# A change to a kernel

A Trainium2 kernel in raw Bass. Each change is traced through the code before it is run; then its result is given, and at the end why.

## The inputs

From the reference program:

~~~python
kernel_name = 'mk_adj_resnorm_d2_adj_r2_647bff'
_drawn_inputs = setup_inputs
def setup_inputs(seed: int=0):
    np.random.seed(seed)
    _w = jnp.asarray
    def _rec_inputs():
        import jax
        import jax.numpy as jnp
        _gk = jax.random.key(seed)
        x = -0.0002928 + 1 * jax.random.normal(jax.random.fold_in(_gk, 1), (2048, 512), jnp.float32)
        _w = (1.0 + jnp.arange(2048, dtype=jnp.float32)) ** (-0.5)
        _w = _w / _w.mean()
        _pij = jnp.clip(0.0078125 * _w[:, None] * _w[None, :], 0.0, 1.0)
        _a = jax.random.uniform(jax.random.fold_in(_gk, 2), (2048, 2048)) < _pij
        _af = _a.astype(jnp.float32)
        adj = _af
        return (x, adj)
    x, adj = _rec_inputs()
    def _L0_gnn_setup():
        import jax, jax.numpy as jnp
        import numpy as np
        N = 2048
        D_IN = 512
        H = 16
        DH = D_IN // H
        ALPHA = 0.2
        MASK_VAL = -65500.0
        key = jax.random.key(seed)
        ks = jax.random.split(key, 7)
        x = jax.random.normal(ks[0], (N, D_IN), dtype=jnp.float32)
        adj = jax.random.randint(ks[1], (N, N), 0, 2).astype(jnp.float32)
        s = 1.0 / np.sqrt(D_IN)
        W_seq = jax.random.normal(ks[2], (D_IN, D_IN), dtype=jnp.float32) * s
        a1 = jax.random.normal(ks[3], (DH,), dtype=jnp.float32) / np.sqrt(DH)
        a2 = jax.random.normal(ks[4], (DH,), dtype=jnp.float32) / np.sqrt(DH)
        W_out = jax.random.normal(ks[5], (D_IN, D_IN), dtype=jnp.float32) * s
        b_out = jax.random.normal(ks[6], (D_IN,), dtype=jnp.float32) * 0.01
        return {'x': x, 'adj': adj, 'W_seq': W_seq, 'a1': a1, 'a2': a2, 'W_out': W_out, 'b_out': b_out}
    _L0_gnn_all = _L0_gnn_setup()
    _L0_gnn_in = {k: v for k, v in _L0_gnn_all.items() if k in ('W_seq', 'a1', 'a2', 'W_out', 'b_out')}
    del _L0_gnn_all
    def _L1_gnn_setup():
        import jax, jax.numpy as jnp
        import numpy as np
        N = 4096
        D = 512
        def adjacent_mat(adj):
            adj = adj + jnp.eye(adj.shape[0], dtype=adj.dtype)
            deg = jnp.sum(adj, axis=1)
            dinv = jnp.where(deg > 0, deg ** (-0.5), 0.0).astype(adj.dtype)
            return dinv[:, None] * adj * dinv[None, :]
        key = jax.random.key(seed)
        k1, k2 = jax.random.split(key)
        x = jax.random.normal(k1, (N, D), dtype=jnp.float32)
        Coefficient2 = 1e-08 * jnp.ones((N, N), dtype=jnp.float32)
        A = jax.random.uniform(k2, (N, N), dtype=jnp.float32)
        return {'x': x, 'Coefficient2': Coefficient2, 'A': A}
    _L1_gnn_all = _L1_gnn_setup()
    _L1_gnn_in = {k: v for k, v in _L1_gnn_all.items() if k in ()}
    del _L1_gnn_all
    return {'x': x, 'adj': adj, 'L0_gnn_W_seq': _L0_gnn_in['W_seq'], 'L0_gnn_a1': _L0_gnn_in['a1'], 'L0_gnn_a2': _L0_gnn_in['a2'], 'L0_gnn_W_out': _L0_gnn_in['W_out'], 'L0_gnn_b_out': _L0_gnn_in['b_out']}
def setup_inputs(seed=0):
    import zlib
    import numpy as np
    out = dict(_drawn_inputs(seed))
    spreads = {}
    factors = {}
    for name, (base, spread) in spreads.items():
        noise = np.random.default_rng([zlib.crc32(name.encode()), seed]).standard_normal(out[name].shape)
        drawn = base * np.exp(spread * noise) if base else spread * noise
        out[name] = jnp.asarray(drawn.astype(out[name].dtype))
    for name, factor in factors.items():
        out[name] = (out[name] * factor).astype(out[name].dtype)
    return out
~~~

## The kernel

This version passes the check below. Parts that the changes do not touch are left out, as marked.

~~~python
import numpy as np
import concourse.bass as bass
from concourse import mybir
from contextlib import ExitStack
def gat_then_normalised_adjacency(nc, x, adj, w_seq, a1, a2, w_out, b_out, out, s1_rows, nonempty_row):
    f32, bf16, f16 = mybir.dt.float32, mybir.dt.bfloat16, mybir.dt.float16
    ALU, ACT, AX = mybir.AluOpType, mybir.ActivationFunctionType, mybir.AxisListType
    P = 128
    N, D = x.shape
    NT = N // P
    H = 16
    DH = D // H
    DV = DH + 1
    KC = D // P
# ... lines 15 to 17 left out
    SPLIT = 2.0 ** 11
    UNSPLIT = 1.0 / SPLIT
    TOP = 2.0 ** 14
    XS = 2.0 ** 9
    ZS = 2.0 ** 4
# ... lines 23 to 31 left out
    assert (2 * NV) % NZ == 0 and (2 * NT) % NG == 0
    ctx = ExitStack()
    with ctx:
        def sb(name, shape, dt):
            return ctx.enter_context(nc.sbuf_tensor(name, shape, dt))
        def sem(name):
            return ctx.enter_context(nc.semaphore(name))
        MT = sb("MT", [P, NT, N], bf16)
        SEQ = sb("SEQ", [P, NT, H, DV], f32)
        X1 = SEQ[:, :, :, :].rearrange("p t h d -> p t (h d)")
        RG = sb("RG", [P, 8192], f32)
# ... lines 43 to 45 left out
        RZ = sb("RZ", [P, 8192], f32)
# ... lines 47 to 56 left out
        hT, xr, vv, ee = wk[:, 0], wk[:, 1], wk[:, 2], wk[:, 3]
        wk2 = RZ[:, 6144:8192].rearrange("p (b u d) -> p b u d", b=2, u=2)
        rr, v2x = wk2[:, 0], wk2[:, 1]
        PNB = 2 * NT * 6 * DV
        RP = sb("RP", [P, 3 * NT * P], f32)
        assert PNB // 2 + NT * 5 * DV <= 3 * NT * P
        PN = RP[:, 0:PNB // 2].bitcast(f16).rearrange("p (u t c d) -> p u t c d", u=2, t=NT, c=6)
        o = PNB // 2
        T = RP[:, o:o + NT * 2 * DV].rearrange("p (t e d) -> p t e d", t=NT, e=2)
# ... lines 66 to 69 left out
        APN = RP[:, 0:2 * NT * P].rearrange("p (u t i) -> p u t i", u=2, t=NT)
        S2P = RP[:, 2 * NT * P:3 * NT * P].bitcast(bf16).rearrange("p (u t i) -> p u t i", u=2, t=NT)
        W5 = sb("W5", [P, 4, D], f32)
        WAtmp = W5[:, :, :].rearrange("p k (h d) -> p (k h) d", d=DH)
        BB = W5[:, 0, :]
        HC = W5[:, 2:4, :]
        s1T = W5[0:H, :, :].rearrange("p k d -> p (k d)")
# ... lines 77 to 86 stand in the diff
        red = sb("red", [P, 2, H], f32)
        KB = sb("KB", [P, 2, NT], f32)
        RS = sb("RS", [P, 2], f32)
        ROW = sb("ROW", [P, NT], f32)
        EMP = sb("EMP", [P, NT], f32)
        DINV = sb("DINV", [P, NT], f32)
        DSX = sb("DSX", [P, NT], f32)
        DSZ = sb("DSZ", [P, NT], f32)
        DSL = sb("DSL", [P, NT], f32)
        NEr = sb("NEr", [NT, P], bf16)
        RD = sb("RD", [P, NT], f32)
        AV = sb("AV", [P, 2, DH], f32)
        WA = sb("WA", [P, KC, 2 * H], f32)
        bst = sb("bst", [P, 2, 6], f32)
        mv = sb("mv", [P, 2, 2], f32)
        vps = sb("vps", [P, 2], f32)
        rstd = sb("rstd", [P, 2], f32)
        mhalf = sb("mhalf", [P, NT], f32)
        RMAX = bass.bass_isa.ReduceOp.max
        pb = [ctx.enter_context(nc.psum_tensor(f"bank{i}", [P, 512], f32)) for i in range(8)]
        consts = sem("consts")
# ... lines 108 to 113 left out
        wa_done = sem("wa_done")
        seq_ps = sem("seq_ps")
        s_ps = sem("s_ps")
        seq_sb = sem("seq_sb")
        s_sb = sem("s_sb")
        adjb_done = sem("adjb_done")
        mask_done = sem("mask_done")
        col_ps = sem("col_ps")
        mtA_ps = sem("mtA_ps")
        mtB_ps = sem("mtB_ps")
        mtA_sb = sem("mtA_sb")
        mtB_sb = sem("mtB_sb")
# ... lines 126 to 131 stand in the diff
        s1T_sb = sem("s1T_sb")
        s1_stored = sem("s1_stored")
        texp_in = sem("texp_in")
        texp_out = sem("texp_out")
        tabs_done = sem("tabs_done")
        ne_sb = sem("ne_sb")
        ne_stored = sem("ne_stored")
        ne_in = sem("ne_in")
# ... lines 140 to 152 left out
        hc_done = sem("hc_done")
        deg_done = sem("deg_done")
        pow_done = sem("pow_done")
        row_done = sem("row_done")
        dscale = sem("dscale")
        wout_in = sem("wout_in")
        bb_in = sem("bb_in")
        xr_in = [sem(f"xr_in{u}") for u in range(2)]
# ... lines 161 to 168 stand in the diff
        v2x_done = sem("v2x_done")
        xh_done = sem("xh_done")
        xl_done = sem("xl_done")
        ap_in = [sem(f"ap_in{u}") for u in range(2)]
        s2_done = sem("s2_done")
        y_ps = sem("y_ps")
# ... lines 175 to 179 left out
        o2_ps = sem("o2_ps")
        ol_done = sem("ol_done")
        var2_done = sem("var2_done")
        rstd2_done = sem("rstd2_done")
        ov_done = sem("ov_done")
        out_ready = sem("out_ready")
        out_st = [sem(f"out_st{u}") for u in range(2)]
        class Steps:
            def __init__(self, s):
                self.s, self.n = s, 0
            def mark(self, ins):
                ins.then_inc(self.s, 1)
                self.n = self.n + 1
            def wait(self, eng):
                eng.wait_ge(self.s, self.n)
            def enter(self, i, start, per):
                self.base, self.start, self.per = self.n, start, per
                self.n = i * per + (self.base - start * per)
            def leave(self, end):
                self.n = self.base + (end - self.start) * self.per
        block = ctx.enter_context(nc.Block())
        DS = bass.ds
        def sums(b, n):
            return pb[b][:, 0:n * 4 * DV].rearrange("p (i e l d) -> p i e l d", i=n, e=2, l=2)
        @block.sync
        def _(sp):
            sp.dma_start(WS, w_seq.rearrange("(k p) d -> p k d", p=P)).then_inc(wseq_in, 16)
            for i, a in enumerate((a1, a2)):
                sp.dma_start(AV[:, i, :], a.rearrange("(o d) -> o d", o=1).broadcast_to([P, DH])).then_inc(a_in, 16)
            def load_x(t, u):
                sp.dma_start(xs[:, u, :], x[DS(t * P, P), :]).then_inc(x_in[u], 16)
            def load_adj(t, u):
                sp.dma_start(adj_f[:, u, :], adj[DS(t * P, P), :]).then_inc(adj_in[u], 16)
# ... lines 213 to 215 left out
            with sp.Fori(1, NT // 2) as p:
# ... lines 217 to 227 left out
            def load_s1(h, u):
                sp.dma_start(S1B[:, u, :], s1_rows[DS(h, 1), :].broadcast_to([P, N])).then_inc(s1b_in[u], 16)
# ... lines 230 to 233 left out
            sp.dma_start(NEB[:, :], nonempty_row.rearrange("(o n) -> o n", o=1).broadcast_to([P, N])).then_inc(ne_in, 16)
            with sp.Fori(1, H // 2) as p:
# ... lines 236 to 243 left out
            sp.dma_start(BB, b_out.rearrange("(o d) -> o d", o=1).broadcast_to([P, D])).then_inc(bb_in, 16)
            def load_xr(t, u):
                sp.dma_start(xr[:, u, :], x[DS(t * P, P), :]).then_inc(xr_in[u], 16)
            def load_ap(t, u):
                sp.dma_start(APN[:, u, :, :],
                             adj.rearrange("(t p) i -> p t i", p=P)[:, :, DS(t * P, P)]).then_inc(ap_in[u], 16)
# ... lines 250 to 256 left out
            with sp.Fori(1, NT // 2) as p:
                for u in range(2):
                    t = p * 2 + u
                    sp.wait_ge(var_done, t - 1)
                    load_xr(t, u)
            with sp.Fori(1, NT // 2) as p:
                for u in range(2):
                    t = p * 2 + u
                    sp.wait_ge(s2_done, t - 1)
                    load_ap(t, u)
            with sp.Fori(0, NT // 2) as p:
                for u in range(2):
                    t = p * 2 + u
                    sp.wait_ge(out_ready, t + 1)
                    sp.dma_start(out[DS(t * P, P), :], yw[:, u, :]).then_inc(out_st[u], 16)
            for u in range(2):
                sp.wait_ge(out_st[u], 16 * (NT // 2))
        @block.gpsimd
        def _(gp):
# ... lines 276 to 293 stand in the diff
                if not first:
                    gp.wait_ge(g_used, h * NT + (NG - NT))
                    gp.wait_ge(z_ready, h * NV - NV)
                    gp.wait_ge(g_ready, h * NT - NT)
                gp.tensor_copy(KB[:, u, :], S2[:, DS(h, 1), :].rearrange("p o t -> p (o t)")).then_inc(kb_ready, 1)
                seq_h = SEQ[:, :, DS(h, 1), :].rearrange("p t o d -> p t (o d)")
                for e, tab in enumerate((EE, FF)):
                    w = tab[:, DS(h, 1), :].rearrange("p o t -> p (o t)").unsqueeze(2).broadcast_to([P, NT, DV])
                    gp.tensor_tensor(V2[:, :, e, :], seq_h, w, ALU.mult).then_inc(v2_ready, 1)
            def combine(h, first=False):
                gp.wait_ge(bank_free, h * NB + 2 * NB)
                for e, tab in enumerate((AA, BBT)):
                    w = tab[:, DS(h, 1), :].rearrange("p o t -> p (o t)").unsqueeze(2).broadcast_to([P, NT, DV])
                    own.mark(gp.tensor_tensor(T[:, :, e, :], T[:, :, e, :], w, ALU.mult))
                own.wait(gp)
                if not first:
                    gp.wait_ge(hid_done, h)
                gp.tensor_tensor(ND[:, :, :], T[:, :, 0, :], T[:, :, 1, :], ALU.add).then_inc(comb_ready, 1)
# ... lines 312 to 317 stand in the diff
            with gp.Fori(1, H // 2 - 1) as p:
                own.enter(p, 1, own_per)
                for u in range(2):
                    prep(p * 2 + (u + 1), 1 - u)
                    combine(p * 2 + (u - 1))
                own.leave(H // 2 - 1)
            prep(H - 1, 1)
# ... lines 325 to 351 stand in the diff
                    last = mm(pb[4][:, 0:2 * H], xT[:, u, k * P:(k + 1) * P], WA[:, k, :], start=(k == 0), stop=(k == KC - 1))
                last.then_inc(s_ps, 1)
            def mask_tiles(t, u, banks_used=True):
                pe.wait_ge(adjb_done, t + 1)
                for j in range(NT):
                    last = mm(pb[7][:, j:j + 1], adj_b[:, u, j * P:(j + 1) * P], ones[:, 0:1], start=False, stop=True,
# ... lines 358 to 360 left out
                for half, (ps, evacuated, bank) in enumerate(((mtA_ps, mtA_sb, 5), (mtB_ps, mtB_sb, 6))):
                    if banks_used:
                        pe.wait_ge(evacuated, t)
                    bk = pb[bank][:, :].bitcast(bf16)
                    for jj in range(HALF):
                        j = half * HALF + jj
                        last = tr(bk[:, jj * P:(jj + 1) * P], mask_b[:, u, j * P:(j + 1) * P], idb[:, :])
                    last.then_inc(ps, 1)
# ... lines 369 to 376 stand in the diff
            x_transpose(2, 0)
            mask_tiles(1, 1)
            with pe.Fori(1, NT // 2 - 1) as p:
                for u in range(2):
                    t = p * 2 + u
                    seq_product(t, u)
                    x_transpose(t + 1, 1 - u)
                    mask_tiles(t, u)
            seq_product(NT - 2, 0)
            x_transpose(NT - 1, 1)
            mask_tiles(NT - 2, 0)
            seq_product(NT - 1, 1)
            mask_tiles(NT - 1, 1)
            pe.wait_ge(s_sb, NT)
            pe.wait_ge(seq_sb, NT)
            for t in range(NT):
                last = tr(pb[t // 4][0:H, (t % 4) * P:(t % 4 + 1) * P], S1[:, :, t], idf[:, :])
                if t % 4 == 3:
                    last.then_inc(s1T_ps, 1)
            tr(pb[4][0:NT, 0:P], EMP[:, :], idf[:, :]).then_inc(ne_ps, 1)
# ... lines 397 to 401 left out
            with pe.Fori(0, H // 2) as p:
                for u in range(2):
                    h = p * 2 + u
                    pe.wait_ge(pn_ready, h + 1)
                    for j in range(NT):
                        s = (u * NT + j) % NG
                        pe.wait_ge(g_ready, h * NT + (j + 1))
                        for i in range(NT):
# ... lines 410 to 412 left out
                            mm(pb[bank][:, c:c + 4 * DV], G[:, s, i * P:(i + 1) * P],
                               PN[:, u, j, 0:4, :].rearrange("p c d -> p (c d)"),
                               start=(j == 0 and i % IB == 0), stop=(j == NT - 1), skip_group_check=True)
                            last = mm(pb[bank][:, c + 2 * DV:c + 4 * DV], MT[:, j, i * P:(i + 1) * P],
# ... lines 417 to 420 left out
            pe.wait_ge(wout_in, 16)
            def hid_transpose(t, u):
                for k in range(KC):
                    last = tr(pb[u][:, k * P:(k + 1) * P], HC[:, u, k * P:(k + 1) * P], idf[:, :])
                last.then_inc(hT_ps, 1)
# ... lines 426 to 432 stand in the diff
            def hid_wait(t):
                pe.wait_ge(hc_done, t + 1)
            for t in range(2):
                hid_wait(t)
                hid_transpose(t, t)
# ... lines 438 to 441 left out
            with pe.Fori(1, NT // 2 - 1) as p:
# ... lines 443 to 450 left out
            def product(t, u, free, free_at, ready, moving, done, each=None):
                if free is not None:
                    pe.wait_ge(free, free_at)
                pe.wait_ge(ready, t + 1)
                for j in range(NT):
                    if each is not None:
                        pe.wait_ge(each, j + 1)
                    for l in range(2):
                        last = mm(pb[4 + 2 * u + l][:, :], S2P[:, u, j, :], moving[:, l, j, :],
                                  start=(j == 0), stop=(j == NT - 1))
                last.then_inc(done, 1)
            product(0, 0, bank_free, (H + 1) * NB, s2_done, XH, y_ps, each=xl_done)
            product(1, 1, None, 0, s2_done, XH, y_ps)
            with pe.Fori(1, NT // 2) as p:
                for u in range(2):
                    t = p * 2 + u
                    product(t, u, yv_done, t - 1, s2_done, XH, y_ps)
            product(0, 0, yv_done, NT - 1, pan_done, ZH, o2_ps, each=zl_done)
            product(1, 1, yv_done, NT, pan_done, ZH, o2_ps)
            with pe.Fori(1, NT // 2) as p:
                for u in range(2):
                    t = p * 2 + u
                    product(t, u, ov_done, t - 1, pan_done, ZH, o2_ps)
# ... lines 474 to 496 stand in the diff
            sc.wait_ge(texp_in, 1)
            A(FF, EE, ACT.Exp, scale=SLOPE).then_inc(act, 1)
            A(AA, AA, ACT.Exp, scale=1.0 - SLOPE).then_inc(act, 1)
            A(BBT, BBT, ACT.Exp, scale=SLOPE - 1.0).then_inc(act, 1)
            sc.wait_ge(act, 3)
            A(EE, EE, ACT.Exp).then_inc(texp_out, 1)
            def low_sums(h, first=False):
                sc.wait_ge(g_used, h * NT + (NT + NG))
                if not first:
                    sc.wait_ge(comb_ready, h)
                for b in range(NB):
                    n = min(IB, NT - b * IB)
                    A(T[:, b * IB:b * IB + n, :, :], sums(b, n)[:, :, :, 1, :], ACT.Copy, scale=UNSPLIT).then_inc(lo_out, 1)
            def high_operands(h, u):
                sc.wait_ge(v2_ready, h * 2 + 2)
                A(PN[:, u, :, 0:5:4, :], V2[:, :, :, :], ACT.Copy, scale=UNSPLIT).then_inc(hi_ready, 1)
            def att_head(h, u, lows=2, first=False, last=False):
                sc.wait_ge(s1b_in[u], (h - u) * 8 + 16)
                sc.wait_ge(kb_ready, h + 1)
                for j in range(NT):
                    if j in ACTZ:
                        n = ACTZ.index(j)
                        if n >= NZ:
                            sc.wait_ge(g_ready, h * NT + (ACTZ[n - NZ] + 1))
                        elif not first:
                            sc.wait_ge(g_ready, h * NT + (ACTZ[n - NZ] + 1 - NT))
                        A(Z[:, (u * NV + n) % NZ, :], S1B[:, u, :], ACT.Relu, bias=KB[:, u, j:j + 1], scale=-1.0).then_inc(z_ready, 1)
# ... lines 524 to 527 left out
            sc.wait_ge(mtA_ps, NT)
            sc.wait_ge(mtB_ps, NT)
# ... lines 530 to 532 left out
            with sc.Fori(1, H // 2 - 1) as p:
# ... lines 534 to 538 left out
            def move_hT(t, u, fresh=False):
                sc.wait_ge(hT_ps, t + 1)
                if not fresh:
                    sc.wait_ge(o_ps, t - 1)
                A(hT[:, u, :], pb[u][:, :], ACT.Copy).then_inc(hT_sb, 1)
            def copy_hid(t, u, fresh=False):
                if not fresh:
                    sc.wait_ge(hT_ps, t - 1)
# ... lines 547 to 554 stand in the diff
            sc.wait_ge(g_ready, H * NT)
            sc.wait_ge(hid_done, H)
            sc.wait_ge(g_used, H * NT + NG)
            copy_hid(0, 0, True)
            copy_hid(1, 1, True)
# ... lines 560 to 583 stand in the diff
                    sc.wait_ge(yv_done, t - 1)
                A(lw[:, u, :], pb[5 + 2 * u][:, :], ACT.Copy, scale=DSL[:, DS(t, 1)]).then_inc(yl_done, 1)
            def high_z(t, u):
                sc.wait_ge(yv_done, t + 1)
                A(ZH[:, 0, DS(t, 1), :].rearrange("p o d -> p (o d)"), yw[:, u, :], ACT.Copy, scale=UNSPLIT).then_inc(zh_done, 1)
            sc.wait_ge(xl_done, NT)
# ... lines 590 to 592 left out
            with sc.Fori(1, NT // 2) as p:
# ... lines 594 to 596 left out
            def low_o(t, u, free, free_at):
                sc.wait_ge(o2_ps, t + 1)
                sc.wait_ge(free, free_at)
                A(lw[:, u, :], pb[5 + 2 * u][:, :], ACT.Copy, scale=UNSPLIT / ZS).then_inc(ol_done, 1)
            for u in range(2):
                low_o(u, u, yv_done, NT)
            with sc.Fori(1, NT // 2) as p:
# ... lines 604 to 606 left out
        def _(ve):
# ... lines 608 to 611 left out
            ws_v = WS.rearrange("p k (h d) -> p (k h) d", d=DH)
            for i in range(2):
                own.mark(V.tensor_tensor(WAtmp, ws_v, AV[:, i, :].unsqueeze(1).broadcast_to([P, KC * H, DH]), ALU.mult))
                own.wait(ve)
                own.mark(V.tensor_reduce(WA[:, :, i * H:(i + 1) * H], WAtmp, AX.X, ALU.add))
                own.wait(ve)
            V.memset(KB[:, :, :], 0.0).then_inc(wa_done, 1)
            def move_xT(t, u, fresh=False):
                ve.wait_ge(xT_ps, t + 1)
                if not fresh:
                    ve.wait_ge(s_ps, t - 1)
                V.tensor_copy(xT[:, u, :], pb[u][:, :]).then_inc(xT_sb, 1)
            def prologue_tile(t, u, fresh=False, more=True, more_fresh=False):
                ve.wait_ge(adjb_done, t + 1)
                own.mark(V.tensor_scalar(EMP[:, DS(t, 1)], RS[:, u:u + 1], 0.0, None, ALU.is_equal))
                V.tensor_copy(ROW[:, DS(t, 1)], RS[:, u:u + 1]).then_inc(row_done, 1)
                own.wait(ve)
                if not fresh:
                    ve.wait_ge(mtB_ps, t - 1)
                V.tensor_scalar(mask_b[:, u, :], adj_b[:, u, :], EMP[:, DS(t, 1)], None, ALU.max).then_inc(mask_done, 1)
                ve.wait_ge(s_ps, t + 1)
                V.tensor_copy(TAB[:, 0:2, :, DS(t, 1)].rearrange("p e h o -> p e (h o)"),
# ... lines 634 to 639 stand in the diff
            move_xT(0, 0, True)
            prologue_tile(0, 0, fresh=True, more_fresh=True)
            prologue_tile(1, 1, fresh=True)
            with ve.Fori(1, NT // 2 - 1) as p:
                own.enter(p, 1, 2)
                for u in range(2):
                    prologue_tile(p * 2 + u, u)
# ... lines 647 to 655 stand in the diff
            V.tensor_scalar(NEr[:, :], pb[4][0:NT, 0:P], -1.0, 1.0, ALU.mult, ALU.add).then_inc(ne_sb, 1)
            ve.wait_ge(col_ps, NT)
            ve.wait_ge(row_done, NT)
            own.mark(V.tensor_tensor(ROW[:, :], pb[7][:, 0:NT], ROW[:, :], ALU.add))
            own.wait(ve)
            own.mark(V.tensor_scalar(ROW[:, :], ROW[:, :], 0.5, 1.0, ALU.mult, ALU.add))
            own.wait(ve)
            V.tensor_scalar(DINV[:, :], ROW[:, :], 1e-30, None, ALU.max).then_inc(deg_done, 1)
            ve.wait_ge(allred, 2)
            c2b = C2[:, :].unsqueeze(2).broadcast_to([P, H, NT])
            own.mark(V.tensor_scalar(VM[:, :], VM[:, :], 1e-30, None, ALU.max))
            own.mark(V.tensor_tensor(EE, S2, c2b, ALU.subtract))
            own.mark(V.tensor_tensor(AA, S1, c2b, ALU.add))
            own.wait(ve)
            own.mark(V.tensor_scalar(BBT, AA, 0.0, None, ALU.max))
            own.wait(ve)
            own.mark(V.tensor_scalar(AA, AA, 0.0, None, ALU.min))
            own.wait(ve)
            V.tensor_scalar(S2, S2, BIG, None, ALU.mult).then_inc(texp_in, 1)
            own.mark(V.tensor_copy(SEQ[:, :, :, DH], VM[:, :].unsqueeze(1).broadcast_to([P, NT, H])))
            own.mark(V.reciprocal(RV[:, :], VM[:, :]))
            own.wait(ve)
            own.mark(V.tensor_scalar(RV[:, :], RV[:, :], TOP * SPLIT, None, ALU.mult))
            own.wait(ve)
            rvb = RV[:, :].unsqueeze(2).broadcast_to([P, H, NT])
            ve.wait_ge(texp_out, 1)
            own.mark(V.tensor_tensor(EE, EE, rvb, ALU.mult))
# ... lines 683 to 695 stand in the diff
                own.mark(V.scalar_tensor_tensor(PN[:, u, :, 5, :], PN[:, u, :, 4, :], -SPLIT, V2[:, :, 1, :], ALU.mult, ALU.add))
                own.wait(ve)
                V.tensor_scalar(PN[:, u, :, 2:4, :].rearrange("p t c d -> p t (c d)"),
                                PN[:, u, :, 4:6, :].rearrange("p t c d -> p t (c d)"), -1.0, None, ALU.mult).then_inc(pn_ready, 1)
            def high_sums(h):
                for b in range(NB):
                    n = min(IB, NT - b * IB)
                    ve.wait_ge(lo_out, h * NB + (b + 1))
                    V.tensor_tensor(T[:, b * IB:b * IB + n, :, :], sums(b, n)[:, :, :, 0, :], T[:, b * IB:b * IB + n, :, :],
                                    ALU.add).then_inc(bank_free, 1)
            def hidden_head(h):
                ve.wait_ge(comb_ready, h + 1)
                own.mark(V.reciprocal(RD[:, :], ND[:, :, DH]))
                own.wait(ve)
                V.scalar_tensor_tensor(SEQ[:, :, DS(h, 1), 0:DH].rearrange("p t o d -> p t (o d)"), ND[:, :, 0:DH],
                                       VM[:, DS(h, 1)], RD[:, :].unsqueeze(2).broadcast_to([P, NT, DH]),
                                       ALU.mult, ALU.mult).then_inc(hid_done, 1)
            def att_head(h, u, first=False, last=False):
                ve.wait_ge(s1b_in[u], (h - u) * 8 + 16)
                ve.wait_ge(kb_ready, h + 1)
                for j in range(NT):
                    s = (u * NT + j) % NG
                    ve.wait_ge(g_used, h * NT + (j + 1))
                    if j in ACTZ:
                        n = ACTZ.index(j)
                        ve.wait_ge(z_ready, h * NV + (n + 1))
                        V.tensor_tensor(G[:, s, :], Z[:, (u * NV + n) % NZ, :], MT[:, j, :], ALU.min).then_inc(g_ready, 1)
                    else:
                        V.scalar_tensor_tensor(G[:, s, :], S1B[:, u, :], KB[:, u, j:j + 1], MT[:, j, :],
                                               ALU.is_lt, ALU.mult).then_inc(g_ready, 1)
                    if j == AT_SUMS and not first:
                        high_sums(h - 1)
                    if j == AT_LOW and not last:
                        low_operands(h + 1, 1 - u)
                    if j == AT_HID and not first:
                        hidden_head(h - 1)
            ve.wait_ge(adjb_done, NT)
            low_operands(0, 0)
# ... lines 734 to 739 stand in the diff
                    att_head(p * 2 + u, u)
                own.leave(H // 2 - 1)
            att_head(H - 2, 0)
            att_head(H - 1, 1, last=True)
            high_sums(H - 1)
            hidden_head(H - 1)
            ve.wait_ge(bb_in, 16)
            def norm_stats(src, u, done, between):
                own.mark(V.bn_stats(bst[:, u, :], src))
                own.wait(ve)
                between()
                own.mark(V.bn_aggr(mv[:, u, :], bst[:, u, :]))
                own.wait(ve)
# ... lines 753 to 771 stand in the diff
                ve.wait_ge(rstd_done, t + 1)
                ve.wait_ge(hc_done, t + 1)
                x1 = X1[:, DS(t, 1), 0:D].rearrange("p o d -> p (o d)")
                own.mark(V.tensor_scalar(x1, rr[:, u, :], mv[:, u, 0:1], rstd[:, u:u + 1], ALU.subtract, ALU.mult))
                own.wait(ve)
                V.tensor_scalar(v2x[:, u, :], x1, DSX[:, DS(t, 1)], None, ALU.mult).then_inc(v2x_done, 1)
            def first_layer(t, u, n=None):
                if n is None or n < NT:
                    add_bias(t, u)
                if n is None or 3 <= n:
                    low_x(t - 3, 1 - u)
                def before():
                    if n is None or 2 <= n < NT + 2:
                        normalise(t - 2, u)
                if n is None or 1 <= n <= NT:
                    elu_and_add(t - 1, 1 - u, before)
                else:
                    before()
            for t in range(4):
                first_layer(t, t % 2, t)
            with ve.Fori(2, NT // 2) as p:
                own.enter(p, 2, 12)
                for u in range(2):
                    first_layer(p * 2 + u, u)
                own.leave(NT // 2)
            for t in range(NT, NT + 3):
                first_layer(t, t % 2, t)
            def restore_and_add(t, u, fresh=False):
                mt = MT[:, :, DS(t * P, P)]
                own.mark(V.tensor_tensor(mt, mt, NEB[:, DS(t * P, P)].unsqueeze(1).broadcast_to([P, NT, P]), ALU.mult))
                own.wait(ve)
                ve.wait_ge(ap_in[u], (t - u) * 8 + 16)
                if not fresh:
                    ve.wait_ge(y_ps, t - 1)
# ... lines 806 to 812 stand in the diff
                    ve.wait_ge(zl_done, t - 1)
                V.scalar_tensor_tensor(yw[:, u, :], pb[4 + 2 * u][:, :], DSZ[:, DS(t, 1)], lw[:, u, :],
                                       ALU.mult, ALU.add).then_inc(yv_done, 1)
            def low_z(t, u):
                ve.wait_ge(zh_done, t + 1)
                zt = lambda l: ZH[:, l, DS(t, 1), :].rearrange("p o d -> p (o d)")
                V.scalar_tensor_tensor(zt(1), zt(0), -SPLIT, yw[:, u, :], ALU.mult, ALU.add).then_inc(zl_done, 1)
            def copy_panel(t, u, free, free_at):
# ... lines 821 to 827 stand in the diff
                low_z(t, t)
                restore_and_add(t + 2, t)
            with ve.Fori(1, NT // 2 - 1) as p:
                own.enter(p, 1, 4)
                for u in range(2):
# ... lines 833 to 835 left out
                    restore_and_add(t + 2, u)
# ... lines 837 to 843 left out
            def o_sum(t, u, between, fresh=False):
                ve.wait_ge(ol_done, t + 1)
                if not fresh:
                    ve.wait_ge(out_st[u], (t - u) * 8)
                own.mark(V.scalar_tensor_tensor(yw[:, u, :], pb[4 + 2 * u][:, :], 1.0 / ZS, lw[:, u, :], ALU.mult, ALU.add))
                own.wait(ve)
                V.tensor_tensor(yw[:, u, :], yw[:, u, :], X1[:, DS(t, 1), 0:D].rearrange("p o d -> p (o d)"), ALU.add).then_inc(ov_done, 1)
                ve.wait_ge(ov_done, t + 1)
                norm_stats(yw[:, u, :], u, var2_done, between)
            def o_norm(t, u):
                ve.wait_ge(rstd2_done, t + 1)
                V.tensor_scalar(yw[:, u, :], yw[:, u, :], mv[:, u, 0:1], rstd[:, u:u + 1], ALU.subtract, ALU.mult).then_inc(out_ready, 1)
# ... lines 856 to 858 left out
            with ve.Fori(1, NT // 2 - 1) as p:
                own.enter(p, 1, 6)
# ... lines 861 to 889 left out
~~~

## The check

Each version is built for the chip and then run in the instruction-level simulator with its race detector on. The run must end, and the outputs must be finite and agree with the reference within bounds. A version can fail by a data race, a semaphore race, a deadlock, NaN or inf, wrong values, a read of memory that it has not written, or a refusal by the build. The simulator fills memory that was never written with NaN and refuses most reads of bytes that still belong to an earlier tile. The race detector takes semaphore waits and drains, with what follows from them, as order. Queue order serves between TensorE's matmuls and transposes, except in the row-tile case below; on another engine it does not order a compute instruction's write after an earlier compute instruction's read, whatever the distance. It also counts as data races, when nothing orders them, two engines on one PSUM bank and 32-partition quadrant, reads included; two matmuls from different row tiles of one tiling mode into one bank and quadrant; and two Pool instructions in which different Q7 cores both read or both write the same 16 partitions, the cores being counted from each operand's start partition. A wait on an engine's compute instruction covers its earlier compute instructions. Most reads of SBUF or PSUM bytes last written under another tensor's name are refused, padding included.

## Change 1, to the kernel above

~~~diff
--- before.py
+++ after.py
@@ -77,10 +77,13 @@
         lw, yw = W5[:, 0:2, :], W5[:, 2:4, :]
         idf = sb("idf", [P, P], f32)
         idb = sb("idb", [P, P], bf16)
+        id2 = sb("id2", [P, P], bf16)
+        mone = sb("mone", [P, 1], f32)
         ones = sb("ones", [P, NT], bf16)
         NEB = sb("NEB", [P, N], bf16)
         TAB = sb("TAB", [P, 6, H, NT], f32)
         S1, S2, EE, FF, AA, BBT = (TAB[:, i] for i in range(6))
+        VMT = T[:, :, 0, 0:H]
         VM = sb("VM", [P, H], f32)
         C2 = sb("C2", [P, H], f32)
         RV = sb("RV", [P, H], f32)
@@ -126,6 +129,7 @@
         dve = sem("dve_step")
         pool = sem("pool_step")
         act = sem("act_step")
+        vm_done = sem("vm_done")
         red_done = sem("red_done")
         allred = sem("allred")
         s1T_ps = sem("s1T_ps")
@@ -161,8 +165,8 @@
         hT_ps = sem("hT_ps")
         hT_sb = sem("hT_sb")
         o_ps = sem("o_ps")
-        v_done = sem("v_done")
-        mn_done = sem("mn_done")
+        xm_done = sem("xm_done")
+        v_added = sem("v_added")
         ex_done = sem("ex_done")
         var_done = sem("var_done")
         rstd_done = sem("rstd_done")
@@ -276,18 +280,18 @@
             own = Steps(pool)
             own.mark(gp.memset(idf[:, :], 0.0))
             own.mark(gp.memset(idb[:, :], 0.0))
+            own.mark(gp.memset(id2[:, :], 0.0))
+            own.mark(gp.memset(mone[:, :], -1.0))
             gp.memset(ones[:, :], 1.0).then_inc(consts, 1)
             gp.memset(MT[:, 0, 0:P], 0.0).then_inc(consts, 1)
             gp.memset(mhalf[:, :], -0.5).then_inc(consts, 1)
             own.wait(gp)
-            for m in (idf, idb):
-                gp.affine_select(out=m[:, :], in_=m[:, :], compare_op=ALU.not_equal, fill=1.0, base=0,
+            for m, one in ((idf, 1.0), (idb, 1.0), (id2, 2.0)):
+                gp.affine_select(out=m[:, :], in_=m[:, :], compare_op=ALU.not_equal, fill=one, base=0,
                                  pattern=[[-1, P]], channel_multiplier=1).then_inc(consts, 1)
             gp.wait_ge(red_done, 2)
             gp.partition_all_reduce(VM[:, :], red[:, 0, :], P, RMAX).then_inc(allred, 1)
             gp.partition_all_reduce(C2[:, :], red[:, 1, :], P, RMAX).then_inc(allred, 1)
-            gp.wait_ge(deg_done, 1)
-            gp.tensor_tensor(DINV[:, :], DINV[:, :], mhalf[:, :], ALU.pow).then_inc(pow_done, 1)
             def prep(h, u, first=False):
                 if not (first and u == 0):
                     gp.wait_ge(pn_ready, h)
@@ -312,6 +316,8 @@
             gp.wait_ge(tabs_done, 1)
             prep(0, 0, True)
             prep(1, 1, True)
+            gp.wait_ge(deg_done, 1)
+            gp.tensor_tensor(DINV[:, :], DINV[:, :], mhalf[:, :], ALU.pow).then_inc(pow_done, 1)
             prep(2, 0)
             combine(0, True)
             own_per = 4
@@ -325,27 +331,48 @@
             combine(H - 3)
             combine(H - 2)
             combine(H - 1)
-            for ready, done in ((var_done, rstd_done), (var2_done, rstd2_done)):
-                with gp.Fori(0, NT // 2) as p:
-                    for u in range(2):
-                        gp.wait_ge(ready, p * 2 + (u + 1))
-                        gp.tensor_tensor(rstd[:, u:u + 1], vps[:, u:u + 1], mhalf[:, 0:1], ALU.pow).then_inc(done, 1)
+            def rstd_of(t, u, ready, done):
+                gp.wait_ge(ready, t + 1)
+                gp.tensor_tensor(rstd[:, u:u + 1], vps[:, u:u + 1], mhalf[:, 0:1], ALU.pow).then_inc(done, 1)
+            def x_minus_1(t, u):
+                gp.wait_ge(xr_in[u], (t - u) * 8 + 16)
+                gp.tensor_tensor(xr[:, u, :], xr[:, u, :], mone[:, :].broadcast_to([P, D]), ALU.add).then_inc(xm_done, 1)
+            x_minus_1(0, 0)
+            x_minus_1(1, 1)
+            gp.wait_ge(ne_in, 16)
+            own.mark(gp.tensor_tensor(MT[:, :, 0:P], MT[:, :, 0:P], NEB[:, 0:P].unsqueeze(1).broadcast_to([P, NT, P]), ALU.mult))
+            gp.wait_ge(ap_in[0], 16)
+            own.wait(gp)
+            own.mark(gp.tensor_tensor(S2P[:, 0, :, :], APN[:, 0, :, :], MT[:, :, 0:P], ALU.add))
+            own.wait(gp)
+            gp.tensor_tensor(S2P[:, 0, 0, :], S2P[:, 0, 0, :], id2[:, :], ALU.add).then_inc(s2_done, 1)
+            rstd_of(0, 0, var_done, rstd_done)
+            rstd_of(1, 1, var_done, rstd_done)
+            with gp.Fori(1, NT // 2) as p:
+                for u in range(2):
+                    x_minus_1(p * 2 + u, u)
+                    rstd_of(p * 2 + u, u, var_done, rstd_done)
+            with gp.Fori(0, NT // 2) as p:
+                for u in range(2):
+                    rstd_of(p * 2 + u, u, var2_done, rstd2_done)
         @block.tensor
         def _(pe):
             mm, tr = nc.tensor.matmul, nc.tensor.transpose
-            pe.wait_ge(consts, 5)
+            pe.wait_ge(consts, 6)
             def x_transpose(t, u):
                 pe.wait_ge(x_in[u], (t - u) * 8 + 16)
                 for k in range(KC):
                     last = tr(pb[u][:, k * P:(k + 1) * P], xs[:, u, k * P:(k + 1) * P], idf[:, :])
                 last.then_inc(xT_ps, 1)
-            def seq_product(t, u, bank_used=True, bank4_used=True):
+            def seq_product(t, u, bank_used=True, bank4_used=True, wa=False):
                 pe.wait_ge(xT_sb, t + 1)
                 if bank_used:
                     pe.wait_ge(seq_sb, t - 1)
                 for k in range(KC):
                     last = mm(pb[2 + u][:, :], xT[:, u, k * P:(k + 1) * P], WS[:, k, :], start=(k == 0), stop=(k == KC - 1))
                 last.then_inc(seq_ps, 1)
+                if wa:
+                    pe.wait_ge(wa_done, 1)
                 if bank4_used:
                     pe.wait_ge(s_sb, t)
                 for k in range(KC):
@@ -369,8 +396,7 @@
             mm(pb[7][:, 0:NT], MT[:, 0, 0:P], ones[:, :], start=True, stop=True, skip_group_check=True)
             x_transpose(0, 0)
             pe.wait_ge(wseq_in, 16)
-            pe.wait_ge(wa_done, 1)
-            seq_product(0, 0, False, False)
+            seq_product(0, 0, False, False, wa=True)
             x_transpose(1, 1)
             mask_tiles(0, 0, False)
             seq_product(1, 1, False)
@@ -426,7 +452,7 @@
             def out_product(t, u, bank_used=True):
                 pe.wait_ge(hT_sb, t + 1)
                 if bank_used:
-                    pe.wait_ge(mn_done, t - 1)
+                    pe.wait_ge(v_added, t - 1)
                 for k in range(KC):
                     last = mm(pb[2 + u][:, :], hT[:, u, k * P:(k + 1) * P], WO[:, k, :], start=(k == 0), stop=(k == KC - 1))
                 last.then_inc(o_ps, 1)
@@ -474,23 +500,27 @@
         @block.scalar
         def _(sc):
             A = nc.scalar.activation
-            def prologue_tile(t, u, fresh=False):
+            def cast_adj(t, u, fresh=False):
                 sc.wait_ge(adj_in[u], (t - u) * 8 + 16)
                 if not fresh:
                     sc.wait_ge(col_ps, t - 1)
                     sc.wait_ge(mask_done, t - 1)
                 A(adj_b[:, u, :], adj_f[:, u, :], ACT.Copy, accum_out=RS[:, u:u + 1]).then_inc(adjb_done, 1)
+            def evacuate(t, u):
                 sc.wait_ge(seq_ps, t + 1)
                 A(SEQ[:, DS(t, 1), :, 0:DH].rearrange("p o h d -> p (o h) d"),
                   pb[2 + u][:, :].rearrange("p (h d) -> p h d", d=DH), ACT.Copy).then_inc(seq_sb, 1)
                 sc.wait_ge(mtA_ps, t + 1)
                 A(MT[:, 0:HALF, DS(t * P, P)],
                   pb[5][:, :].bitcast(bf16).rearrange("p (j i) -> p j i", i=P), ACT.Copy).then_inc(mtA_sb, 1)
-            prologue_tile(0, 0, True)
-            prologue_tile(1, 1, True)
+            cast_adj(0, 0, True)
+            cast_adj(1, 1, True)
+            evacuate(0, 0)
             with sc.Fori(1, NT // 2) as p:
                 for u in range(2):
-                    prologue_tile(p * 2 + u, u)
+                    cast_adj(p * 2 + u, u)
+                    evacuate(p * 2 + (u - 1), 1 - u)
+            evacuate(NT - 1, 1)
             for k in range(KC):
                 sc.wait_ge(s1T_ps, k + 1)
                 A(s1T[:, k * 512:(k + 1) * 512], pb[k][0:H, :], ACT.Copy, scale=-BIG).then_inc(s1T_sb, 1)
@@ -547,8 +577,8 @@
                 A(HC[:, u, :].rearrange("p (h d) -> p h d", d=DH),
                   SEQ[:, DS(t, 1), :, 0:DH].rearrange("p o h d -> p (o h) d"), ACT.Copy).then_inc(hc_done, 1)
             def elu_exp(t, u):
-                sc.wait_ge(mn_done, t + 1)
-                A(ee[:, u, :], ee[:, u, :], ACT.Exp).then_inc(ex_done, 1)
+                sc.wait_ge(v_added, t + 1)
+                A(ee[:, u, :], vv[:, u, :], ACT.Exp).then_inc(ex_done, 1)
             def high_x(t, u):
                 sc.wait_ge(v2x_done, t + 1)
                 A(XH[:, 0, DS(t, 1), :].rearrange("p o d -> p (o d)"), v2x[:, u, :], ACT.Copy, scale=UNSPLIT).then_inc(xh_done, 1)
@@ -560,24 +590,24 @@
             move_hT(0, 0, True)
             copy_hid(2, 0)
             move_hT(1, 1, True)
+            def first_layer(t, u, n=None):
+                if n is None or n < NT - 1:
+                    move_hT(t + 1, 1 - u)
+                if n is None or n < NT - 2:
+                    copy_hid(t + 2, u)
+                if n is None or n < NT:
+                    elu_exp(t, u)
+                if n is None or n >= 2:
+                    high_x(t - 2, u)
+            sc.wait_ge(hT_ps, 2)
+            copy_hid(3, 1)
             elu_exp(0, 0)
+            first_layer(1, 1, 1)
             with sc.Fori(1, NT // 2 - 1) as p:
                 for u in range(2):
-                    t = p * 2 + u
-                    copy_hid(t + 1, 1 - u)
-                    move_hT(t, u)
-                    elu_exp(t - 1, 1 - u)
-                    high_x(t - 2, u)
-            copy_hid(NT - 1, 1)
-            move_hT(NT - 2, 0)
-            elu_exp(NT - 3, 1)
-            high_x(NT - 4, 0)
-            move_hT(NT - 1, 1)
-            elu_exp(NT - 2, 0)
-            high_x(NT - 3, 1)
-            elu_exp(NT - 1, 1)
-            high_x(NT - 2, 0)
-            high_x(NT - 1, 1)
+                    first_layer(p * 2 + u, u)
+            for t in range(NT - 2, NT + 2):
+                first_layer(t, t % 2, t)
             def low_y(t, u, fresh=False):
                 sc.wait_ge(y_ps, t + 1)
                 if not fresh:
@@ -634,6 +664,10 @@
                               pb[4][:, 0:2 * H].rearrange("p (e h) -> p e h", e=2)).then_inc(s_sb, 1)
                 if more:
                     move_xT(t + 1, 1 - u, more_fresh)
+                ve.wait_ge(seq_sb, t + 1)
+                V.tensor_reduce(VMT[:, DS(t, 1), :].rearrange("p o h -> p (o h)"),
+                                SEQ[:, DS(t, 1), :, 0:DH].rearrange("p o h d -> p (o h) d"), AX.X, ALU.max,
+                                apply_absolute_value=True).then_inc(vm_done, 1)
                 ve.wait_ge(mtB_ps, t + 1)
                 V.tensor_copy(MT[:, HALF:NT, DS(t * P, P)],
                               pb[6][:, :].bitcast(bf16).rearrange("p (j i) -> p j i", i=P)).then_inc(mtB_sb, 1)
@@ -647,9 +681,8 @@
                 own.leave(NT // 2 - 1)
             prologue_tile(NT - 2, 0)
             prologue_tile(NT - 1, 1, more=False)
-            ve.wait_ge(seq_sb, NT)
-            V.tensor_reduce(red[:, 0, :], SEQ[:, :, :, 0:DH].rearrange("p t h d -> p h t d"), AX.XY, ALU.max,
-                            apply_absolute_value=True).then_inc(red_done, 1)
+            ve.wait_ge(vm_done, NT)
+            V.tensor_reduce(red[:, 0, :], VMT.rearrange("p t h -> p h t"), AX.X, ALU.max).then_inc(red_done, 1)
             ve.wait_ge(s_sb, NT)
             V.tensor_reduce(red[:, 1, :], S2, AX.X, ALU.max).then_inc(red_done, 1)
             ve.wait_ge(ne_ps, 1)
@@ -683,13 +716,6 @@
             own.mark(V.tensor_tensor(FF, FF, rvb, ALU.mult))
             own.wait(ve)
             V.memset(RD[:, :], 1.0).then_inc(tabs_done, 1)
-            ve.wait_ge(pow_done, 1)
-            own.mark(V.scalar_tensor_tensor(DINV[:, :], ROW[:, :], 0.0, DINV[:, :], ALU.is_gt, ALU.mult))
-            own.wait(ve)
-            V.tensor_scalar(DSX[:, :], DINV[:, :], XS * SPLIT, None, ALU.mult).then_inc(dscale, 1)
-            V.tensor_scalar(DSZ[:, :], DINV[:, :], 0.5 / XS * ZS * SPLIT, None, ALU.mult).then_inc(dscale, 1)
-            V.tensor_scalar(DSL[:, :], DINV[:, :], 0.5 / XS * ZS, None, ALU.mult).then_inc(dscale, 1)
-            ve.wait_ge(dscale, 3)
             def low_operands(h, u):
                 ve.wait_ge(hi_ready, h + 1)
                 own.mark(V.scalar_tensor_tensor(PN[:, u, :, 1, :], PN[:, u, :, 0, :], -SPLIT, V2[:, :, 0, :], ALU.mult, ALU.add))
@@ -734,6 +760,13 @@
             ve.sem_inc(bank_free, NB)
             att_head(0, 0, first=True)
             att_head(1, 1)
+            ve.wait_ge(pow_done, 1)
+            own.mark(V.scalar_tensor_tensor(DINV[:, :], ROW[:, :], 0.0, DINV[:, :], ALU.is_gt, ALU.mult))
+            own.wait(ve)
+            V.tensor_scalar(DSX[:, :], DINV[:, :], XS * SPLIT, None, ALU.mult).then_inc(dscale, 1)
+            V.tensor_scalar(DSZ[:, :], DINV[:, :], 0.5 / XS * ZS * SPLIT, None, ALU.mult).then_inc(dscale, 1)
+            V.tensor_scalar(DSL[:, :], DINV[:, :], 0.5 / XS * ZS, None, ALU.mult).then_inc(dscale, 1)
+            ve.wait_ge(dscale, 3)
             with ve.Fori(1, H // 2 - 1) as p:
                 own.enter(p, 1, 6)
                 for u in range(2):
@@ -753,19 +786,17 @@
                 V.tensor_scalar(vps[:, u:u + 1], mv[:, u, 1:2], EPS, None, ALU.add).then_inc(done, 1)
             def add_bias(t, u):
                 ve.wait_ge(o_ps, t + 1)
-                own.mark(V.tensor_tensor(vv[:, u, :], pb[2 + u][:, :], BB, ALU.add))
-                own.wait(ve)
-                V.tensor_scalar(ee[:, u, :], vv[:, u, :], 0.0, None, ALU.min).then_inc(mn_done, 1)
+                V.tensor_tensor(vv[:, u, :], pb[2 + u][:, :], BB, ALU.add).then_inc(v_added, 1)
             def low_x(t, u):
                 ve.wait_ge(xh_done, t + 1)
                 xt = lambda l: XH[:, l, DS(t, 1), :].rearrange("p o d -> p (o d)")
                 V.scalar_tensor_tensor(xt(1), xt(0), -SPLIT, v2x[:, u, :], ALU.mult, ALU.add).then_inc(xl_done, 1)
             def elu_and_add(t, u, between):
+                ve.wait_ge(xm_done, t + 1)
+                own.mark(V.scalar_tensor_tensor(rr[:, u, :], vv[:, u, :], 0.0, xr[:, u, :], ALU.max, ALU.add))
+                own.wait(ve)
                 ve.wait_ge(ex_done, t + 1)
-                own.mark(V.scalar_tensor_tensor(rr[:, u, :], vv[:, u, :], 0.0, ee[:, u, :], ALU.max, ALU.add))
-                own.wait(ve)
-                ve.wait_ge(xr_in[u], (t - u) * 8 + 16)
-                own.mark(V.scalar_tensor_tensor(rr[:, u, :], rr[:, u, :], -1.0, xr[:, u, :], ALU.add, ALU.add))
+                own.mark(V.scalar_tensor_tensor(rr[:, u, :], ee[:, u, :], 1.0, rr[:, u, :], ALU.min, ALU.add))
                 own.wait(ve)
                 norm_stats(rr[:, u, :], u, var_done, between)
             def normalise(t, u):
@@ -806,7 +837,7 @@
                 own.mark(V.tensor_tensor(S2P[:, u, :, :], APN[:, u, :, :], mt, ALU.add))
                 own.wait(ve)
                 diag = S2P[:, u, DS(t, 1), :].rearrange("p o i -> p (o i)")
-                V.scalar_tensor_tensor(diag, idb[:, :], 2.0, diag, ALU.mult, ALU.add).then_inc(s2_done, 1)
+                V.tensor_tensor(diag, diag, id2[:, :], ALU.add).then_inc(s2_done, 1)
             def z_sum(t, u, fresh=False):
                 ve.wait_ge(yl_done, t + 1)
                 if not fresh:
@@ -821,7 +852,6 @@
                 ve.wait_ge(free, free_at)
                 V.tensor_copy(S2P[:, u, :, :], MT[:, :, DS(t * P, P)]).then_inc(pan_done, 1)
             ve.wait_ge(ne_in, 16)
-            restore_and_add(0, 0, True)
             restore_and_add(1, 1, True)
             for t in range(2):
                 z_sum(t, t, True)
~~~

### Trace

1. The diff, in order.
   - Allocations: `id2` [128,128] bf16, `mone` [128,1] f32, and `VMT`, a view of `T` inside `RP`.
   - Semaphores: `vm_done` is added; `v_done`/`mn_done` become `xm_done`/`v_added`.
   - Pool start: two more memsets, and a third `affine_select` on `id2`. The DINV `pow` moves after `prep(1, 1)`.
   - Pool tail: `rstd_of`, `x_minus_1`, and panel 0 of `S2P`/`MT`.
   - PE: waits `consts` 6; `wa_done` moves into `seq_product`; `out_product` waits `v_added`.
   - ScalarE: prologue split into `cast_adj`/`evacuate`; `elu_exp` reads `vv`; first-layer order changes.
   - VectorE: per-tile maxima into `VMT`, a smaller final reduce, the DINV block moved after `att_head(1, 1)`, new `add_bias` and `elu_and_add`, `id2` on the diagonal, and `restore_and_add(0, 0, True)` removed.

2. Does `consts` reach 6? Memsets of `ones`, `MT` and `mhalf` give 3, and three selects give 3 more. The select inputs are covered by `own.wait(gp)` at pool 4. The count is exact. The growth is 256 B + 4 B per partition, which is small.

3. Is `VMT` free in the prologue? PNB = 2·16·6·33 = 6336, so `T` covers `RP` words 3168 to 4223. The printed views of `RP` are attention and later panels; lines 66 to 69 are left out. Each tile writes 16 words at stride 66. The final reduce waits `vm_done` 16, the read is under the same tensor, and every word it reads was written.

4. Can the ScalarE order stall? The order is cast 0, cast 1, evac 0, cast 2, evac 1, and so on to cast 15, evac 14, evac 15.
   - Cast 2 needs `col_ps` 1 and `mask_done` 1, both from tile 0. Evac 0 needs `seq_ps` 1 and `mtA_ps` 1, which PE gives in `mask_tiles(0, 0, False)` without waiting for an evacuation.
   - VectorE tile 0 issues `move_xT(1)` before its `seq_sb` 1 wait, so PE gets tile 1.
   - For a middle tile t=8, VectorE needs `seq_sb` 9, from evac 8 after cast 9. Cast 9 needs `col_ps` 8 and `mask_done` 8, from tile 7. No cycle appears.
   - `RS[:, u]` is overwritten by cast t after `mask_done` t-1, which covers the earlier ROW copy on VectorE.

5. Does the moved `pow` block anything? Pool waits `deg_done` 1, which VectorE gives before `tabs_done`. `prep(2, 0)` follows it, and VectorE asks for `pow_done` only after head 1. `ROW` is still intact then. This closes.

6. Buffers of the new ELU.
   - `vv[u]` is read by exp(t) and rewritten by `add_bias(t+2)`. VectorE passed `ex_done` t+1 in `elu_and_add(t)` before that.
   - `ee[u]` is rewritten by exp(t) after `v_added` t+1, which covers VectorE's read for t-2.
   - `xr[u]` is reloaded after `var_done` t-1, and VectorE had waited `xm_done` for the earlier tile.
   - The algebra max(v,0) + (x-1) + min(exp v, 1) equals the former sum.

7. The step counter `own` on VectorE needs a count, since `add_bias` lost its mark. The loop keeps `with ve.Fori(2, NT // 2) as p:` and `own.enter(p, 2, 12)`; no hunk touches those lines. Old marks per `first_layer(t, u)`: `add_bias` 1, `elu_and_add` 2, `norm_stats` 2 (`bn_stats`, `bn_aggr`), `normalise` 1. That is 6, or 12 per trip, matching the constant. New marks: `add_bias` 0 (the instruction carries `.then_inc(v_added, 1)`), `elu_and_add` 2, `norm_stats` 2, `normalise` 1. That is 5, or 10 per trip.

8. The loop run by hand, with base B = `own.n` after the four unrolled calls. Those count in Python, so B equals the real value of `dve_step`.
   - Trip p=2: `enter` sets n = 24 + (B-24) = B. Ten marks are issued and the waits run up to B+10. All are met, and the semaphore ends at B+10.
   - Trip p=3: `enter` sets n = 36 + (B-24) = B+12. `first_layer(6, 0)` runs `add_bias` and `low_x`, neither of which marks. `elu_and_add(5, 1)` then marks once, making the semaphore B+11, and `own.wait(ve)` asks for B+13.
   - Does anything else increment `dve`? The printed code increments it only through `Steps.mark` on this queue. The next mark sits behind the blocked wait, so B+13 is never reached.
   - A last trip p=7 would ask for values based on B+60 against real B+50, but it is never reached.

9. Who else halts? `var_done` stops at 5, so Pool blocks on `var_done` 6 in `rstd_of(5, 1)`. SP blocks once it needs more of `var_done`. ScalarE waits for more `v2x_done`, and PE for more `hT_sb`. Nothing frees VectorE.

10. The Pool panel 0. `MT[:, :, 0:P]` is written after `combine(H - 1)` passed `bank_free`, which comes after VectorE's and PE's last attention reads. `S2P` begins at word 4096 and overlaps `V2` and `ND`, so the write also needs VectorE's last `hidden_head` read of `ND` to be past. Whether `ap_in` carries that rests on the SP waits in lines 250 to 256, which are left out, so no fault is claimed. The first `s2_done` increment is Pool's, issued before `rstd_of(0, 0)`. VectorE's own increments come after it has waited on `rstd_done`, so the two are ordered.

11. Weighing: the prologue, `VMT`, `pow` and ELU buffers close. The possible `ND` overlap depends on unseen lines. The counter mismatch, 10 marks against a stride of 12, is certain on every schedule and should stop VectorE in the second trip of the first-layer loop. The expected failure is a hang.

Verdict before the run: it deadlocks (chance of passing: 3 in 100).

### Result

The version failed with a data race.

~~~text
RaceCondition: Single-core race (core 0)
WRITE(W5) without proper synchronization with prior op READ(W5) which is PE instruction #8935, but this WRITE is only synchronized with PE instructions through #8930.
Prior Instruction I-2100 :  PE Matmult wait:S[hc_done]>=R[PE_tmp_2097] out=[dt.float32@bank1_set:[[512, 128], [1, 128]]] in=[dt.float32@idf_set:[[128, 128], [1, 128]], dt.float32@W5_set+1536:[[2048, 128], [1, 128]]] start_tensor_calc=True stop_tensor_calc=True is_transpose=True tile_size=(128, 128) tile_position=(0, 0) 
Current Instruction I-2882 : ACT Activation wait:S[hT_ps]>=2 out=[dt.float32@W5_set+1536:[[2048, 128], [1, 512]]] in=[dt.float32@SEQ_set+1584:[[8448, 128], [33, 16], [1, 32]], 0, 1, 0] func=ActivationFunctionType.Copy  update:S[hc_done]++1
~~~

## Trying a fix

ScalarE's I-2882 rewrites `HC[:, 1]` (`W5_set+1536`) while PE's I-2100 (#8935), a `hid_transpose` into bank 1, reads it; `hT_ps` 2 cannot cover that read. The change copies tile 3 twice: `copy_hid(3, 1)` stands before `elu_exp(0, 0)`, and `first_layer(1, 1, 1)` calls `copy_hid(t + 2, u)` again. The first copy makes `hc_done` 4 and releases transpose 3; the second writes under it. One copy must go; the separate one, since the loop continues `first_layer`'s order. Hidden behind: steps 7 and 8's stride, 10 not 12; `elu_and_add(0)` reads `vv` before any wait covers `add_bias(0)`, so it needs `v_added`. Pool's `S2P` write likely overlaps `ND`, so it should wait `hid_done`.

~~~diff
--- before.py
+++ after.py
@@ -343,4 +343,5 @@
             own.mark(gp.tensor_tensor(MT[:, :, 0:P], MT[:, :, 0:P], NEB[:, 0:P].unsqueeze(1).broadcast_to([P, NT, P]), ALU.mult))
             gp.wait_ge(ap_in[0], 16)
+            gp.wait_ge(hid_done, H)
             own.wait(gp)
             own.mark(gp.tensor_tensor(S2P[:, 0, :, :], APN[:, 0, :, :], MT[:, :, 0:P], ALU.add))
@@ -600,6 +601,4 @@
                 if n is None or n >= 2:
                     high_x(t - 2, u)
-            sc.wait_ge(hT_ps, 2)
-            copy_hid(3, 1)
             elu_exp(0, 0)
             first_layer(1, 1, 1)
@@ -793,4 +792,5 @@
                 V.scalar_tensor_tensor(xt(1), xt(0), -SPLIT, v2x[:, u, :], ALU.mult, ALU.add).then_inc(xl_done, 1)
             def elu_and_add(t, u, between):
+                ve.wait_ge(v_added, t + 1)
                 ve.wait_ge(xm_done, t + 1)
                 own.mark(V.scalar_tensor_tensor(rr[:, u, :], vv[:, u, :], 0.0, xr[:, u, :], ALU.max, ALU.add))
@@ -822,5 +822,5 @@
                 first_layer(t, t % 2, t)
             with ve.Fori(2, NT // 2) as p:
-                own.enter(p, 2, 12)
+                own.enter(p, 2, 10)
                 for u in range(2):
                     first_layer(p * 2 + u, u)
~~~

Each tile is now copied once, so `hc_done` t+1 again means tile t, and ScalarE's second write is gone. The stride 10 matches five marks per call. The wait on `v_added` asks only for an instruction already issued, and `hid_done` H comes from `hidden_head(H - 1)`, which does not need the Pool panel, so neither closes a cycle. The remaining risk lies in the unseen SP and PE lines and in later phases that the failed run never reached. Chance of passing: 83 in 100.

The patched version passed the check.

The run confirms the four edits together; the patched version was not run on a chip. Deleting the surplus copy cures the reported race. No run tested the stride, the `v_added` wait or the `hid_done` wait alone. The last rests on a guess at left-out lines. Panel 0 of `S2P` covers words 4096 to 5119, so whether it meets `ND` at all turns on where lines 66 to 69 place `ND`, and the waits in lines 250 to 256 may already give that order.

## Why change 1 failed

One increment of `hc_done` must stand for one tile. Before the change ScalarE's calls gave each tile one copy, so PE's wait for t+1 named tile t. The duplicate makes every wait from tile 4 on one copy too weak.

Results on a chip could be wrong: rewriting tile 3 probably stores equal values, but PE may pass its wait for tile 4 while `HC[:, 0]` still holds tile 2. Nothing printed orders that copy first.

The trace in hindsight. Step 1 noted "first-layer order changes", but no later step unrolled it. Step 6, "Buffers of the new ELU", checked `vv`, `ee` and `xr` and never `HC` or `hc_done`. Listing the ScalarE copies gives 0, 1, 2, 3, 3, 4, so five increments by the time tile 3 is finished.

Step 6 also missed the first read of `vv`: `add_bias` lost its `own.wait`, and `elu_and_add` now reads `vv` ahead of its `ex_done` wait, which would have carried the order through `v_added`. At tile 0 no earlier step wait stands in for it. No run showed this race.

Steps 7 and 8 recount correctly, 10 marks against 12. The hang is real in the code but was not run, and the patched version has `own.enter(p, 2, 10)`. Step 11 called it the expected failure, although it needs VectorE's trip p=3 and the duplicate copy sits before ScalarE's loop. Its "ELU buffers close" repeats step 6's gap on `vv` and is false at tile 0.

Step 4 has a slip that does not change its conclusion: `seq_ps` 1 comes from `seq_product(0, 0, ...)`, not from `mask_tiles`.

Step 10 rightly claimed no fault on `ND`: the run of the patched version, with the added wait in it, does not settle whether one was there. Its "so the write also needs" was argued from the whole of `S2P` and not shown for panel 0 alone.

To carry over. When a software-pipelined sequence is refactored into a helper beside hand-written prologue calls, list every call with its tile index. Where the consumers wait for t+1, check that each tile's producer runs exactly once, with one increment.
